# A change to a kernel

A Trainium2 kernel in raw Bass. Each change is traced through the code before it is run; then its result is given, and at the end why.

## The inputs

From the reference program:

~~~python
kernel_name = 'mk_decoder_preln_d1_seqx_r4_f9e012'
~~~

The reference program's inputs, by name, type and shape:

~~~text
x: float32 [1, 2048, 256]
ctx_1024: float32 [1, 1601, 256]
mask_BxSxS2_bf1: bool [1, 2048, 1601]
L0_attn_Wq: float32 [256, 256]
L0_attn_bq: float32 [256]
L0_attn_Wv: float32 [256, 256]
L0_attn_bv: float32 [256]
L0_attn_anomaly_matrix: float32 [256, 256]
L0_xattn_Wq: float32 [256, 256]
L0_xattn_Wkv: float32 [256, 512]
L0_xattn_Wo: float32 [256, 256]
L0_ffn_W1: float32 [4, 256, 1024]
L0_ffn_b1: float32 [4, 1024]
L0_ffn_W2: float32 [4, 1024, 256]
L0_ffn_b2: float32 [4, 256]
L0_ffn_Wg: float32 [256, 4]
L0_ffn_bg: float32 [4]
~~~

## The kernel

This version passes the check below. Parts that the changes do not touch are left out, as marked.

~~~python
from contextlib import ExitStack
import numpy as np
import concourse.bass as bass
from concourse import mybir
ALU = mybir.AluOpType
ACT = mybir.ActivationFunctionType
AX = mybir.AxisListType
F32 = mybir.dt.float32
F32R = mybir.dt.float32r
F16 = mybir.dt.float16
BF16 = mybir.dt.bfloat16
U8 = mybir.dt.uint8
I32 = mybir.dt.int32
U32 = mybir.dt.uint32
P = 128
N = 2048
D = 256
C = D // P
T = N // P
M = 1601
H = 4
HD = D // H
KB = 402
# ... lines 24 to 26 left out
NB = N // 512
E = 4
DF = 1024
FC = DF // P
EPS = 1e-5
PAD_BIAS = -3.38e38
MAX_CAP = 3.0e38
MASKED = 3.4e38
REGION = N + P
SPARE = E * REGION
REC = D + 4
# ... lines 38 to 43 stand in the diff
WE = 2 * C * DF
NG = -(-MC // 4)
XG = [range(4 * g, min(4 * g + 4, MC)) for g in range(NG)]
BANKS = {("x", 2, 2): 0, ("x", 2, 3): 1, ("xn",): 2, ("x", 3, 0): 0, ("xq",): 2, ("qs",): 2,
         ("x", 3, 1): 1, ("x", 3, 2): 2, ("s", 0): 0, ("x", 3, 3): 1, ("s", 1): 2, ("s", 2): 0,
         ("sum",): 2, ("s", 3): 0, ("o",): 1, ("x", 0, 0): 0, ("wo",): 1, ("x", 0, 1): 1,
         ("x", 0, 2): 0, ("x", 0, 3): 2, ("x", 1, 0): 1, ("x", 1, 1): 0, ("x3",): 2, ("x", 1, 2): 1,
         ("gate",): 2, ("x", 1, 3): 0, ("x", 2, 0): 1, ("x", 2, 1): 2, ("rank",): 0}
# ... lines 52 to 57 left out
def build(nc, io):
    with ExitStack() as ctx:
        emit(nc, io, ctx)
def emit(nc, io, ctx):
    def sb(name, shape, dt, on=None):
        return (on or ctx).enter_context(nc.sbuf_tensor(name, shape, dt))
    def sem(name):
        return ctx.enter_context(nc.semaphore(name))
# ... lines 66 to 69 left out
    scores = ctx.enter_context(nc.psum_tensor("scores", [P, 4, 512], F32))
    flip = ctx.enter_context(nc.psum_tensor("flip", [P, 3, 512], F32))
    self_out = flip[:, 2, :]
    cross_out = ctx.enter_context(nc.psum_tensor("cross_out", [P, 512], F32))
    ident = sb("ident", [P, P], F32)
    barrier = sb("barrier", [P, 4], F32)
    below = sb("below", [P, P], BF16)
    ones = sb("ones", [P, P], BF16)
    minus_half = sb("minus_half", [P, T], F32)
    plus_half = sb("plus_half", [P, T], F32)
    token = sb("token", [P, 1], F32)
    expert_w = sb("expert_w", [P, E], F32)
# ... lines 82 to 87 stand in the diff
    wo_cross = sb("wo_cross", [P, 2, C, D], F32R)
    region_base = sb("region_base", [P, E], F32)
    lane = sb("lane", [P, 1], F32)
    sixteenth = sb("sixteenth", [P, T], F32)
    block_no = sb("block_no", [P, 2, BLOCKS], F32)
    count = sb("count", [P, E], F32)
    over = sb("over", [P, E, T], F32)
    need = sb("need", [P, E], F32)
# ... lines 96 to 102 left out
    b1_row = sb("b1_row", [P, E * DF], F32, ffn)
    b2_row = sb("b2_row", [P, E * D], F32, ffn)
# ... lines 105 to 107 left out
    hidden = sb("hidden", [P, DF], F32, ffn)
    ht = sb("ht", [P, 2, FC, P], F32R, ffn)
    base_f = sb("base_f", [P, D], F32, ffn)
    out_f = sb("out_f", [P, 2, D], F32, ffn)
    who = sb("who", [P, RING, 1], U32, ffn)
    bs_f = sb("bs_f", [P, 6], F32, ffn)
    mv_f = sb("mv_f", [P, 2], F32, ffn)
    rs_f = sb("rs_f", [P, 2], F32, ffn)
# ... lines 116 to 122 stand in the diff
    biases_loaded = sem("biases_loaded")
    pro = ExitStack()
    w_raw = sb("w_raw", [P, 3, C, D], F32, pro)
    w_self = sb("w_self", [P, 3, 2, C, D], F32R, pro)
    x_all = sb("x_all", [P, T, D], F32, pro)
# ... lines 128 to 133 stand in the diff
    rstd_pro = sb("rstd_pro", [P, T], F32, pro)
    std_pro = sb("std_pro", [P, T], F32, pro)
    norm_eps = sb("norm_eps", [P, T], F32, pro)
    norm_inv = sb("norm_inv", [P, T], F32, pro)
    row_scale = sb("row_scale", [P, T], F32, pro)
    bq_col = sb("bq_col", [P, C], F32, pro)
    bv_row = sb("bv_row", [P, D], F32, pro)
    pro.close()
    keys_cross = sb("keys_cross", [P, 2, H, MP], F32R, keep)
    vals_cross = sb("vals_cross", [P, MC, H, 2, HD], F16, keep)
    pro2 = ExitStack()
    w2_raw = sb("w2_raw", [P, 4, C, D], F32, pro2)
    wk_dup = sb("wk_dup", [P, 2, C, H, 2, HD], F32R, pro2)
    wv_cross = sb("wv_cross", [P, 2, C, D], F32R, pro2)
    ctx_raw = sb("ctx_raw", [P, C, KB], F32, pro2)
    ctx_t = sb("ctx_t", [P, 2, C, MP], F32R, pro2)
    v_f32 = sb("v_f32", [P, MC, D], F32, pro2)
    v_max = sb("v_max", [P, 2, 4], F32, pro2)
    v_top = sb("v_top", [P, 2], F32, pro2)
    pro2.close()
# ... lines 154 to 161 stand in the diff
    mask_bias = sb("mask_bias", [P, MP], BF16, loop)
    exp_cross = sb("exp_cross", [P, 2, MP], F32, loop)
    ps_cross = sb("ps_cross", [P, 4, 2, 512], F16, loop)
    x1 = sb("x1", [P, D], F32, loop)
    x1_old = sb("x1_old", [P, D], F32, loop)
    xn = sb("xn", [P, D], F32, loop)
    xt = sb("xt", [P, 2, C, P], F32R, loop)
    qs = sb("qs", [P, H, 2, HD], F32R, loop)
# ... lines 170 to 209 left out
    pro_q_ready = sem("pro_q_ready")
    pro_q_hi = sem("pro_q_hi")
    pro_q_lo = sem("pro_q_lo")
    pro_u_ready = sem("pro_u_ready")
    u_hi_ready = sem("u_hi_ready")
    u_lo_ready = sem("u_lo_ready")
    u_stored = sem("u_stored")
# ... lines 217 to 222 stand in the diff
    cross_w_hi = sem("cross_w_hi")
    cross_w_lo = sem("cross_w_lo")
    ctx_loaded = sem("ctx_loaded")
    ctx_hi = sem("ctx_hi")
    ctx_lo = sem("ctx_lo")
    cross_k_ready = sem("cross_k_ready")
    cross_k_hi = sem("cross_k_hi")
# ... lines 230 to 234 left out
    norm_step = sem("norm_step")
# ... lines 236 to 316 left out
    b_loaded = sem("b_loaded")
# ... lines 318 to 337 left out
    def bank(use):
        return BANKS[use]
    GROUPS = N // 512
# ... lines 341 to 361 left out
    def _(sp):
        x_rows = io["x"].rearrange("(t p) d -> p t d", p=P)
        sp.dma_start(x_all[:, 0:4, :], x_rows[:, 0:4, :]).then_inc(x_rows_loaded[0], 16)
        for n, w in enumerate(("WqT", "WvT", "AT")):
            sp.dma_start(w_raw[:, n, :, :], io[w].rearrange("(c p) n -> p c n", p=P)).then_inc(self_w_loaded, 16)
        for g in range(1, 4):
            sp.dma_start(x_all[:, 4 * g:4 * g + 4, :], x_rows[:, 4 * g:4 * g + 4, :]).then_inc(x_rows_loaded[g], 16)
        sp.dma_start(bq_col[:, :], io["bq"].rearrange("(c p) -> p c", p=P), allow_slow_non_contiguous=True).then_inc(biases_loaded, 16)
        sp.dma_start(bv_row[:, :], bass.AP(io["bv"].tensor, 0, [[0, P], [1, D]])).then_inc(biases_loaded, 16)
        sp.dma_start(bg_row[:, :], bass.AP(io["bg"].tensor, 0, [[0, P], [1, E]])).then_inc(biases_loaded, 16)
        sp.dma_start(wg[:, :, :], io["Wg"].rearrange("(c p) e -> p c e", p=P)).then_inc(biases_loaded, 16)
        wkv = io["Wkv"].rearrange("(c p) n -> p c n", p=P)
        sp.dma_start(w2_raw[:, 0, :, :], wkv[:, :, 0:D]).then_inc(cross_w_loaded, 16)
        sp.dma_start(w2_raw[:, 1, :, :], wkv[:, :, D:2 * D]).then_inc(cross_w_loaded, 16)
        sp.dma_start(w2_raw[:, 2, :, :], io["xWq"].rearrange("(c p) n -> p c n", p=P)).then_inc(cross_w_loaded, 16)
        sp.dma_start(w2_raw[:, 3, :, :], io["Wo"].rearrange("(c p) n -> p c n", p=P)).then_inc(cross_w_loaded, 16)
# ... lines 378 to 381 left out
        ctx_v = io["ctxT"].rearrange("(c p) m -> p c m", p=P)
# ... lines 383 to 392 left out
        def loads_a(t):
            sp.dma_start(u_tile[:, :, :].bitcast(F32), u_dram[bass.ds(t, 1), :, :, :].rearrange("a p c s -> p (a c) s")).then_inc(u_loaded, 16)
        def loads_x(t):
            sp.dma_start(x_tile[:, :], io["x"][bass.ds(t * P, P), :]).then_inc(x_loaded, 16)
        def loads_m(t):
            sp.dma_start(mask_tile[:, :], io["mask"][bass.ds(t * P, P), :]).then_inc(mask_loaded, 16)
        w1_pieces = io["W1"].rearrange("e (q r) (s f) -> (e q) (r s) f", q=4, s=2)
        w2_pieces = io["W2"].rearrange("e (q r p) d -> (e q) p r d", q=4, p=P)
        def load_piece(t):
            sp.dma_start(w_piece[:, 0, :].bitcast(F32), w1_pieces[bass.ds(t, 1), :, :].rearrange("a p f -> p (a f)")).then_inc(piece_loaded, 16)
            sp.dma_start(w_piece[:, 1, :].bitcast(F32).rearrange("p (r d) -> p r d", r=2),
                         w2_pieces[bass.ds(t, 1), :, :, :].rearrange("a p r d -> p (a r) d")).then_inc(piece_loaded, 16)
        def keep_piece(t):
            for part, held in ((0, w_high), (1, w_piece)):
                sp.dma_start(w1_dram[part, bass.ds(t, 1), :, :].rearrange("a p f -> p (a f)"), held[:, 0, :].bitcast(F32)).then_inc(piece_kept, 16)
                sp.dma_start(w2_dram[part, bass.ds(t, 1), :, :].rearrange("a p f -> p (a f)"), held[:, 1, :].bitcast(F32)).then_inc(piece_kept, 16)
# ... lines 409 to 411 left out
        def pad_block(t):
            sp.wait_ge(pads_out, 16 * t)
            sp.dma_start(regions[bass.ds(t, 1), :, :, :].rearrange("a p e c -> p (a e) c"),
# ... lines 415 to 450 left out
            for part in range(2):
                sp.dma_start(whole[:, part, :, :], w2_parts[part, e, :, :, :].rearrange("q p f -> p q f")).then_inc(w2_loaded, 16)
        pad_block(T)
        sp.wait_ge(piece_kept, 64 * T)
        sp.wait_ge(scores_ready, 4 * T)
        load_w1(0)
        load_w1(1)
        sp.wait_ge(x1_ready, T)
        load_w1(2)
        load_w1(3)
        sp.dma_start(b1_row[:, :], bass.AP(io["b1"].tensor, 0, [[0, P], [1, E * DF]])).then_inc(b_loaded, 16)
        sp.dma_start(b2_row[:, :], bass.AP(io["b2"].tensor, 0, [[0, P], [1, E * D]])).then_inc(b_loaded, 16)
        sp.wait_ge(cross_scores_ready, 8 * T)
        for e in range(E - 1):
            load_w2(e)
        sp.wait_ge(cross_p_used, 16 * T)
        load_w2(E - 1)
        sp.wait_ge(spare_stored, 16 * E)
        sp.wait_ge(pads_out, 16 * (T + 1))
        sp.wait_ge(routed, 16 * T)
        sp.wait_ge(table_ready, 4)
        def load_rows(b, k):
            if k >= 1:
                sp.wait_ge(rows_loaded, 16 * b)
            row = sp.value_load(table[0:1, 0, bass.ds(b, 1)], min_val=0, max_val=XROWS - P)
            sp.dma_start(rows[:, k % RING, :], rows_dram[bass.ds(row, P), :]).then_inc(rows_loaded, 16)
        for b in range(2):
            load_rows(b, b)
# ... lines 479 to 487 left out
    def _(pool):
# ... lines 489 to 492 left out
        pool.memset(plus_half[:, :], 0.5).then_inc(constants_set, 1)
# ... lines 494 to 506 left out
                  allow_small_or_imprecise_dtypes=True).then_inc(constants_set, 1)
        pool.iota(block_no[:, 1, :], pattern=[[P, BLOCKS]], base=0, channel_multiplier=0,
                  allow_small_or_imprecise_dtypes=True).then_inc(constants_set, 1)
        pool.wait_ge(constants_set, 2)
        pool.affine_select(out=ident[:, :], in_=ident[:, :], compare_op=ALU.not_equal, fill=1.0, base=0,
                           pattern=[[-1, P]], channel_multiplier=1).then_inc(constants_set, 1)
        pool.affine_select(out=below[:, :], in_=below[:, :], compare_op=ALU.is_gt, fill=0.0, base=0,
                           pattern=[[1, P]], channel_multiplier=-1).then_inc(constants_set, 1)
# ... lines 515 to 520 stand in the diff
            pool.tensor_tensor(std_pro[:, cols], mv_pro[:, cols, 1], plus_half[:, cols], ALU.pow).then_inc(pro_powers, 1)
        pool.wait_ge(v_max_part, 4)
        pool.partition_all_reduce(v_max[:, 1, :], v_max[:, 0, :], P, bass.bass_isa.ReduceOp.max).then_inc(v_pool_step, 1)
        pool.wait_ge(prologue_done, 3)
        pool.memset(mask_bias[:, M:MP], PAD_BIAS).then_inc(padding_set, 1)
        pool.memset(pads[:, :], 0.0).then_inc(padding_set, 1)
        pool.wait_ge(padding_set, 2)
        pool.memset(pads[:, D:REC], NOBODY).then_inc(padding_set, 1)
# ... lines 529 to 532 left out
        def body(j, k):
# ... lines 534 to 539 left out
            if b:
# ... lines 541 to 547 left out
                pool.tensor_scalar(mask_bias[:, 0:M], mask_tile[:, :], -1.0, MASKED, ALU.add, ALU.mult).wait_op(constants_set, CONSTANTS, "sem-ge").then_inc(bias_ready, 1)
            if a:
                if b:
                    pool.wait_ge(coef_step, 2 * j)
                pool.tensor_copy(norm_col[:, :], norms[:, bass.ds(j, 1)]).wait_op(constants_set, CONSTANTS, "sem-ge").then_inc(norm_ready, 1)
            if a:
                pool.wait_ge(piece_hi, j + 1)
                pool.wait_ge(self_max, j + 1)
                pool.tensor_tensor(w_piece[:, :, :], w_piece[:, :, :].bitcast(F32), w_high[:, :, :].bitcast(F32),
                                   ALU.subtract).then_inc(piece_lo, 1)
            if c:
                pool.wait_ge(stats3, 2 * (j - 1))
                pool.tensor_tensor(rs3[:, 1:2], rs3[:, 0:1], minus_half[:, 0:1], ALU.pow).then_inc(rstd3, 1)
            if a:
                pool.wait_ge(stats1, 2 * j + 2)
                pool.tensor_tensor(rs1[:, 1:2], rs1[:, 0:1], minus_half[:, 0:1], ALU.pow).then_inc(rstd1, 1)
            if c:
# ... lines 565 to 568 left out
                pool.tensor_scalar(token[:, :], token[:, :], float(P), 1.0, ALU.add, ALU.mult).wait_op(constants_set, CONSTANTS, "sem-ge").then_inc(token_next, 1)
# ... lines 570 to 572 left out
                pool.indirect_dma_start(out=rows_dram[:, :], out_offset=bass.IndirectOffsetOnAxis(ap=dest_i[:, 0:1], axis=0),
                                        in_=record[:, :], in_offset=None).wait_op(constants_set, CONSTANTS, "sem-ge").then_inc(routed, 16)
        run_pipeline(pool, body)
        last_row = pool.to_reg(N - 1)
        def blocks(b, k):
            def norm(b, k):
                pool.wait_ge(f_eps, b + 1)
                pool.tensor_tensor(rs_f[:, 1:2], rs_f[:, 0:1], minus_half[:, 0:1], ALU.pow).then_inc(f_rstd, 1)
# ... lines 581 to 589 left out
            if k >= 1:
# ... lines 591 to 594 left out
                pool.indirect_dma_start(out=io["out"][:, :],
                                        out_offset=bass.IndirectOffsetOnAxis(ap=who[:, (k - 1) % RING, 0:1], axis=0),
# ... lines 597 to 600 left out
    def _(pe):
        def three(out, lhs, rhs, first=True, last=True):
            n = 0
            for c in range(C):
                for a, b in ((0, 0), (0, 1), (1, 0)):
                    mm = pe.matmul(out, lhs(a, c), rhs(b, c), start=(n == 0 and first), stop=(n == 3 * C - 1 and last))
                    n += 1
            return mm
# ... lines 609 to 619 left out
        def flip_x_pro(g):
            for c in range(C):
# ... lines 622 to 624 left out
                for n in range(4):
                    tr = pe.transpose(flip[:, c, n * P:(n + 1) * P], x_all[:, 4 * g + n, c * P:(c + 1) * P], ident[:, :])
# ... lines 627 to 647 left out
        for m in range(MC):
# ... lines 649 to 654 left out
            three(flip[0:rows, m % 2, 0:D], lambda a, c: ctx_t[:, a, c, m * P:m * P + rows],
                  lambda b, c: wv_cross[:, b, c, :]).then_inc(cross_v_ready, 1)
        for g in range(4):
            for h in range(H):
                if g:
                    pe.wait_ge(cross_k_lo, H * (g - 1) + h + 1)
                elif h < 2:
# ... lines 662 to 667 left out
        def self_scores(j, k, n):
# ... lines 669 to 672 left out
            elif k == 1:
# ... lines 674 to 676 left out
        def self_flip(j, k, g):
            use = ("s", g)
            if g % 2 == 0:
                pe.wait_ge(self_exp, 2 * j + g // 2 + 1)
            for n in range(4):
                m = 4 * g + n
                tr = pe.transpose(flip[:, bank(use), n * P:(n + 1) * P], exp_self[:, m * P:(m + 1) * P], ident[:, :])
            tr.then_inc(self_flipped, 1)
        def self_values(j, k, g):
            pe.wait_ge(self_p_lo, 4 * j + g + 1)
# ... lines 687 to 693 stand in the diff
            if h == 0 and half == 0:
                pe.wait_ge(qt_ready, j)
            if h == 0 and k < T:
                pe.wait_ge(self_exp, 2 * j + half + 1)
            if h > 0 or k >= T:
                pe.wait_ge(cross_max_ready if half else cross_max_half, 4 * (j - 1) + h)
            for n in (2 * half, 2 * half + 1):
                for part in range(2):
                    mm = pe.matmul(scores[:, n, 0:KB], qt[:, h, :], keys_cross[:, part, h, n * KB:(n + 1) * KB],
                                   start=(part == 0), stop=(part == 1))
            mm.then_inc(cross_scores_ready, 1)
        def cross_flip(j, k, h, g):
# ... lines 706 to 709 left out
            for n, m in enumerate(XG[g]):
                rows = P if m < MC - 1 else MLAST
                tr = pe.transpose(flip[0:rows, bank(use), n * P:(n + 1) * P], exp_cross[:, h % 2, m * P:m * P + rows], ident[:, :])
            tr.then_inc(cross_flipped, 1)
        def cross_values(j, k, h, g):
# ... lines 715 to 718 left out
            for n, m in enumerate(XG[g]):
# ... lines 720 to 722 left out
                mm = pe.matmul(cross_out[:, h * P:h * P + HD], ps_cross[0:rows, g, 1, n * P:(n + 1) * P],
                               vals_cross[0:rows, m, h, 0, :], start=False, stop=(m == MC - 1), skip_group_check=True)
            mm.then_inc(cross_p_used, 1)
        def small(use, j, k, ready, value, filled, work):
            pe.wait_ge(ready, value)
            work(flip[:, bank(use), :]).then_inc(filled, 1)
# ... lines 729 to 738 left out
        def gate(out):
            for c in range(C):
                mm = pe.matmul(out[:, 0:E], x3t[:, c, :], wg[:, c, :], start=(c == 0), stop=(c == C - 1))
            return mm
# ... lines 743 to 745 left out
        def body(j, k):
# ... lines 747 to 796 left out
            if a:
                if k == 1:
                    pe.wait_ge(self_p_lo, 4 * j)
                elif k > 0:
# ... lines 801 to 806 left out
            if a:
                if k == 1:
                    pe.wait_ge(qt_ready, j)
                elif k > 0:
# ... lines 811 to 915 left out
        def blocks(b, k):
            if k == 0:
                flip_x(0, 0)
            if k >= 1:
                for n in range(2):
                    pe.wait_ge(f_gelu, 2 * (b - 1) + n + 1)
                    for c in range(4):
                        f = 4 * n + c
                        tr = pe.transpose(flip[:, n, c * P:(c + 1) * P], hidden[:, f * P:(f + 1) * P], ident[:, :])
                    tr.then_inc(f_h_flipped, 1)
            if k < BLOCKS:
                off = pe.value_load(table[0:1, 3, bass.ds(b, 1)], min_val=0, max_val=(E - 1) * WE)
# ... lines 928 to 931 left out
                for n in range(2):
                    three(scores[:, n, :], lambda a, c: xt_f[:, a, c, :],
                          lambda p, c: w1s[:, bass.ds(off + (p * C + c) * DF + n * 512, 512)]).then_inc(f_h, 1)
            if k < BLOCKS - 1:
                flip_x(b + 1, k + 1)
            if k >= 1:
                if k == 1:
                    pe.wait_ge(w2_loaded, 32 * E)
                off2 = pe.value_load(table[0:1, 3, bass.ds(b - 1, 1)], min_val=0, max_val=(E - 1) * WE)
                if k >= 2:
                    pe.wait_ge(f_out, b - 1)
                for f in range(FC):
                    if f % 4 == 0:
                        pe.wait_ge(f_ht_lo, 2 * (b - 1) + f // 4 + 1)
                    for a, p in ((0, 0), (0, 1), (1, 0)):
                        mm = pe.matmul(cross_out[:, 0:D], ht[:, a, f, :], w2s[:, bass.ds(off2 + (p * FC + f) * D, D)],
                                       start=(f == 0 and a == 0 and p == 0), stop=(f == FC - 1 and a == 1))
                mm.then_inc(f_y, 1)
        run_blocks(pe, blocks)
    @block.scalar
    def _(act):
        def copy(out, in_, **kw):
            return act.activation(out, in_, ACT.Copy, **kw)
        act.wait_ge(self_w_loaded, 16 * 3)
        for n in range(3):
            copy(w_self[:, n, 0, :, :], w_raw[:, n, :, :]).then_inc(self_w_hi, 1)
        def u_hi(g):
            for o in range(C):
# ... lines 960 to 963 left out
                act.activation(u_out[:, :, o, :], out[:, :].rearrange("p (t s) -> p t s", t=4), ACT.Copy,
                               scale=1.0 / 16.0).then_inc(u_hi_ready, 1)
        def xt_hi_pro(g):
            for c in range(C):
# ... lines 968 to 971 left out
                copy(xt_pro[:, g % 2, 0, c, :], flip[:, c, :]).then_inc(pro_xt_hi, 1)
        xt_hi_pro(0)
        act.wait_ge(biases_loaded, 64)
        for g in range(GROUPS):
            for o in range(C):
                act.wait_ge(pro_q_ready, C * g + o + 1)
                act.activation(keys_self[:, 0, o, g * 512:(g + 1) * 512], scores[:, o, :], ACT.Identity,
                               bias=bq_col[:, o:o + 1]).then_inc(pro_q_hi, 1)
            if g < GROUPS - 1:
# ... lines 981 to 987 stand in the diff
                for dup in range(2):
                    copy(wk_dup[:, 0, :, :, dup, :], w2_raw[:, 0, :, :].rearrange("p c (h d) -> p c h d", h=H)).then_inc(cross_w_hi, 1)
                for n, w in ((1, wv_cross), (2, wq_cross), (3, wo_cross)):
                    copy(w[:, 0, :, :], w2_raw[:, n, :, :]).then_inc(cross_w_hi, 1)
            act.wait_ge(ctx_loaded, 16 * (g + 1))
            act.wait_ge(v_scale_step, 1)
            copy(ctx_t[:, 0, :, g * KB:min((g + 1) * KB, M)], ctx_raw[:, :, 0:min(KB, M - g * KB)]).then_inc(ctx_hi, 1)
        for m in range(MC):
# ... lines 996 to 998 left out
            copy(v_f32[0:rows, m, :], flip[0:rows, m % 2, 0:D]).then_inc(cross_v_copied, 1)
        act.wait_ge(u_stored, 16 * GROUPS)
        act.wait_ge(u_lo_ready, C * GROUPS)
        act.wait_ge(pro_v_lo, 4 * GROUPS)
        for g in range(4):
            for h in range(H):
                act.wait_ge(cross_k_ready, H * g + h + 1)
                copy(keys_cross[:, 0, h, g * KB:(g + 1) * KB], scores[:, h, 0:KB]).then_inc(cross_k_hi, 1)
                if g >= 2:
                    for m in value_chunks(H * (g - 2) + h):
                        act.wait_ge(v_scale_step, 4)
                        act.activation(vals_cross[:, m, :, 0, :], v_f32[:, m, :].rearrange("p (h d) -> p h d", h=H), ACT.Copy,
                                       scale=v_scale[:, 0:1]).then_inc(cross_v_hi, 1)
        copy(barrier[:, 0:1], ident[:, 0:1]).then_inc(prologue_done, 1)
        act.wait_ge(prologue_done, 3)
        def piece_high(j):
            act.wait_ge(piece_loaded, 32 * (j + 1))
            copy(w_high[:, :, :], w_piece[:, :, :].bitcast(F32)).then_inc(piece_hi, 1)
        def cross_hi(j, k, h, g):
            use = ("x", h, g)
            t = j - stage_of(use)
            act.wait_ge(cross_flipped, 16 * t + 4 * h + g + 1)
            if h + g + k > 3 + 0:
                pass
            w = len(XG[g]) * P
            rows = P if g < NG - 1 else MLAST
            if not (k == 1 and h == 0):
                act.wait_ge(cross_p_used, 16 * t + 4 * h + g - 3)
# ... lines 1027 to 1037 stand in the diff
                cross_hi(j, k, 2, 2)
            if b:
                act.wait_ge(xn_flipped, j)
                copy(xt[:, 0, :, :], flip[:, bank(("xn",)), 0:D].rearrange("p (c s) -> p c s", c=C)).then_inc(xt_hi, 1)
            if c:
                cross_hi(j, k, 2, 3)
            if a:
                piece_high(j)
            if b:
# ... lines 1047 to 1049 left out
                copy(qs[:, :, 0, :], flip[:, bank(("xq",)), 0:D].rearrange("p (h d) -> p h d", h=H)).then_inc(qs_hi, 1)
            if c:
                cross_hi(j, k, 3, 0)
            if b:
# ... lines 1054 to 1056 left out
                act.activation(qt[:, :, :], flip[:, bank(("qs",)), :].rearrange("p (h s) -> p h s", h=H), ACT.Copy,
                               scale=HD ** -0.5).then_inc(qt_ready, 1)
# ... lines 1059 to 1077 left out
            if c:
                act.wait_ge(o_flipped, j - 1)
                copy(ot[:, 0, :, :], flip[:, bank(("o",)), 0:D].rearrange("p (c s) -> p c s", c=C)).then_inc(ot_hi, 1)
# ... lines 1081 to 1091 left out
            if c:
# ... lines 1093 to 1095 left out
                copy(x3t[:, :, :], flip[:, bank(("x3",)), 0:D].rearrange("p (c s) -> p c s", c=C)).then_inc(x3t_ready, 1)
# ... lines 1097 to 1106 left out
        def self_exps(j, k, half):
# ... lines 1108 to 1113 left out
            act.activation(exp_self[:, half * N // 2:(half + 1) * N // 2].rearrange("p (n s) -> p n s", n=NB // 2),
                           scores[:, banks, :], ACT.Exp, bias=sneg[:, 0:1],
                           accum_out=sden[:, half:half + 1]).then_inc(self_exp, 1)
        def cross_exp(j, k, h, half):
# ... lines 1118 to 1122 left out
            act.activation(exp_cross[:, h % 2, cols], exp_cross[:, h % 2, cols], ACT.Exp, bias=xneg[:, h % 2, 1:2],
                           scale=-1.0, accum_out=xden[:, half, h:h + 1]).then_inc(cross_exp_ready, 1)
        run_pipeline(act, body)
        copy(barrier[:, 0:1], ident[:, 0:1]).then_inc(attention_done, 1)
        act.wait_ge(attention_done, 3)
        def blocks(b, k):
            def x_hi_f(b):
                act.wait_ge(f_x_flipped, b + 1)
                copy(xt_f[:, 0, :, :], self_out[:, 0:D].rearrange("p (c s) -> p c s", c=C)).then_inc(f_xt_hi, 1)
# ... lines 1132 to 1137 left out
            if k >= 1:
                for n in range(2):
# ... lines 1140 to 1142 left out
                    copy(ht[:, 0, 4 * n:4 * n + 4, :], flip[:, n, :].rearrange("p (c s) -> p c s", c=4)).then_inc(f_ht_hi, 1)
# ... lines 1144 to 1151 left out
    def _(dve):
        def low(out, full, hi):
            return dve.tensor_tensor(out, full, hi, ALU.subtract)
        def statistics_pro(g):
# ... lines 1156 to 1163 left out
            dve.tensor_scalar(var_eps[:, 4 * g:4 * g + 4], mv_pro[:, 4 * g:4 * g + 4, 1], EPS, None, ALU.add).then_inc(pro_var_ready, 1)
        def scale_rows(g):
            cols = slice(4 * g, 4 * g + 4)
            dve.wait_ge(pro_powers, 2 * g + 2)
            dve.scalar_tensor_tensor(out=norms[:, cols], in0=rstd_pro[:, cols], scalar=float(D) ** 0.5, in1=std_pro[:, cols],
                                     op0=ALU.mult, op1=ALU.mult).then_inc(norm_step, 1)
            dve.wait_ge(norm_step, 4 * g + 1)
            dve.tensor_scalar(norm_eps[:, cols], norms[:, cols], 1e-9, None, ALU.add).then_inc(norm_step, 1)
            dve.wait_ge(norm_step, 4 * g + 2)
            dve.reciprocal(norm_inv[:, cols], norm_eps[:, cols]).then_inc(norm_step, 1)
            dve.wait_ge(norm_step, 4 * g + 3)
            dve.tensor_tensor(row_scale[:, cols], norm_inv[:, cols], rstd_pro[:, cols], ALU.mult).then_inc(norm_step, 1)
            dve.wait_ge(norm_step, 4 * g + 4)
            for t in range(4 * g, 4 * g + 4):
                dve.tensor_scalar(x_all[:, t, :], x_all[:, t, :], mv_pro[:, t, 0:1], row_scale[:, t:t + 1],
                                  ALU.subtract, ALU.mult).then_inc(rows_scaled, 1)
        def xt_lo_pro(g):
            for c in range(C):
                dve.wait_ge(pro_xt_hi, C * g + c + 1)
                low(xt_pro[:, g % 2, 1, c, :], flip[:, c, :], xt_pro[:, g % 2, 0, c, :].bitcast(F32)).then_inc(pro_xt_lo, 1)
        def u_lo(g):
            for o in range(C):
                dve.wait_ge(u_hi_ready, C * g + o + 1)
                out = self_out if o == 0 else cross_out
                dve.scalar_tensor_tensor(out=u_out[:, :, C + o, :], in0=out[:, :].rearrange("p (t s) -> p t s", t=4),
                                         scalar=1.0 / 16.0, in1=u_out[:, :, o, :].bitcast(F32), op0=ALU.mult,
                                         op1=ALU.subtract).then_inc(u_lo_ready, 1)
        dve.memset(ctx_t[:, :, :, M:MP].bitcast(F32), 0.0).then_inc(v_scale_step, 1)
        statistics_pro(0)
        for n in range(3):
            if n == 1:
                scale_rows(0)
            dve.wait_ge(self_w_hi, n + 1)
# ... lines 1197 to 1205 stand in the diff
                cols = slice(g * 512, (g + 1) * 512)
                dve.scalar_tensor_tensor(out=keys_self[:, 1, o, cols], in0=scores[:, o, :], scalar=bq_col[:, o:o + 1],
                                         in1=keys_self[:, 0, o, cols].bitcast(F32), op0=ALU.add,
                                         op1=ALU.subtract).then_inc(pro_q_lo, 1)
            if g < GROUPS - 1:
                xt_lo_pro(g + 1)
            if g < GROUPS - 2:
                statistics_pro(g + 2)
            for n in range(4):
                dve.wait_ge(pro_v_ready, 4 * g + n - n % 2 + 2)
                if 4 * g + n >= 2:
                    dve.wait_ge(pro_v_hi, 4 * g + n - 1)
                    dve.wait_ge(pro_v_lo, 4 * g + n - 1)
                dve.tensor_tensor(v_tmp[:, n % 2, :], scores[:, 2 + n // 2, (n % 2) * D:(n % 2 + 1) * D], bv_row[:, :],
                                  ALU.add).then_inc(pro_v_biased, 1)
                if n % 2:
# ... lines 1222 to 1229 stand in the diff
            if g == 0:
                for dup in range(2):
                    dve.wait_ge(cross_w_hi, dup + 1)
                    for c in range(C):
                        op = low(wk_dup[:, 1, c, :, dup, :], w2_raw[:, 0, c, :].rearrange("p (h d) -> p h d", h=H),
                                 wk_dup[:, 0, c, :, dup, :].bitcast(F32))
                    if dup:
                        op.then_inc(cross_w_lo, 1)
            if g == 1:
                for n, w in ((1, wv_cross), (2, wq_cross), (3, wo_cross)):
                    dve.wait_ge(cross_w_hi, 2 + n)
                    low(w[:, 1, :, :], w2_raw[:, n, :, :], w[:, 0, :, :].bitcast(F32)).then_inc(cross_w_lo, 1)
            dve.wait_ge(ctx_hi, g + 1)
            cols = slice(g * KB, min((g + 1) * KB, M))
            low(ctx_t[:, 1, :, cols], ctx_raw[:, :, 0:min(KB, M - g * KB)], ctx_t[:, 0, :, cols].bitcast(F32)).then_inc(ctx_lo, 1)
        dve.wait_ge(u_stored, 16 * GROUPS)
        for g in range(4):
            for h in range(H):
                if g == 0:
                    dve.wait_ge(cross_v_copied, MC)
                    dve.tensor_reduce(v_max[:, 0, h:h + 1], v_f32[:, MC * h // H:MC * (h + 1) // H, :], AX.XY, ALU.max,
                                      apply_absolute_value=True).then_inc(v_max_part, 1)
                dve.wait_ge(cross_k_hi, H * g + h + 1)
                cols = slice(g * KB, (g + 1) * KB)
                low(keys_cross[:, 1, h, cols], scores[:, h, 0:KB], keys_cross[:, 0, h, cols].bitcast(F32)).then_inc(cross_k_lo, 1)
                if g == 1 and h == H - 1:
                    dve.wait_ge(v_pool_step, 2)
                    dve.tensor_reduce(v_top[:, 0:1], v_max[:, 1, :], AX.X, ALU.max).then_inc(v_top_ready, 1)
                    dve.wait_ge(v_top_ready, 1)
                    dve.tensor_scalar(v_top[:, 1:2], v_top[:, 0:1], 1e-30, 1.0 / V_TOP, ALU.max, ALU.mult).then_inc(v_scale_step, 1)
                    dve.wait_ge(v_scale_step, 2)
                    dve.tensor_copy(v_scale[:, 1:2], v_top[:, 1:2]).then_inc(v_scale_step, 1)
                    dve.reciprocal(v_scale[:, 0:1], v_top[:, 1:2]).then_inc(v_scale_step, 1)
                if g >= 2:
                    for m in value_chunks(H * (g - 2) + h):
                        dve.wait_ge(cross_v_hi, m + 1)
                        dve.wait_ge(v_scale_step, 4)
# ... lines 1267 to 1272 stand in the diff
        dve.wait_ge(prologue_done, 3)
        def cross_lo(j, k, h, g):
            use = ("x", h, g)
            t = j - stage_of(use)
            w = len(XG[g]) * P
            rows = P if g < NG - 1 else MLAST
            dve.wait_ge(cross_p_hi, 16 * t + 4 * h + g + 1)
# ... lines 1280 to 1286 stand in the diff
        def cross_max(j, k, h, half):
            dve.wait_ge(cross_scores_ready, 8 * (j - 1) + 2 * h + half + 1)
            if half == 0:
                if h == 0:
                    dve.wait_ge(bias_ready, j)
                if h >= 2 or k >= 2:
                    dve.wait_ge(cross_flipped, 16 * (j - 1) + 4 * (h - 1))
            else:
                dve.wait_ge(cross_max_half, 4 * (j - 1) + h + 1)
            cols = slice(2 * half * KB, 2 * (half + 1) * KB)
            dve.tensor_tensor_reduce(exp_cross[:, h % 2, cols].rearrange("p (n s) -> p n s", n=2),
                                     scores[:, 2 * half:2 * half + 2, 0:KB],
                                     mask_bias[:, cols].rearrange("p (n s) -> p n s", n=2), -1.0,
                                     xneg[:, h % 2, 0:1] if half else MAX_CAP, ALU.add, ALU.min,
                                     xneg[:, h % 2, half:half + 1]).wait_op(constants_set, CONSTANTS, "sem-ge").then_inc(cross_max_ready if half else cross_max_half, 1)
        def body(j, k):
# ... lines 1303 to 1307 left out
            if b:
                dve.wait_ge(xt_hi, j)
                low(xt[:, 1, :, :], flip[:, bank(("xn",)), 0:D].rearrange("p (c s) -> p c s", c=C),
# ... lines 1311 to 1316 left out
            if b:
                dve.wait_ge(qs_hi, j)
                low(qs[:, :, 1, :], flip[:, bank(("xq",)), 0:D].rearrange("p (h d) -> p h d", h=H),
                    qs[:, :, 0, :].bitcast(F32)).then_inc(qs_lo, 1)
            if a:
                part_max(j, k, 3)
                dve.wait_ge(max_part, 4 * j + 4)
                dve.tensor_reduce(sneg[:, 0:1], smax[:, :], AX.X, ALU.max, negate=True).then_inc(self_max, 1)
# ... lines 1325 to 1336 left out
            if c:
                dve.wait_ge(cross_exp_ready, 8 * (j - 1))
                dve.tensor_tensor(xcoef[:, 2, :], xden[:, 0, :], xden[:, 1, :], ALU.add).then_inc(o_step, 1)
                dve.wait_ge(o_step, 3 * (j - 1) - 2)
                dve.reciprocal(xcoef[:, 0, :], xcoef[:, 2, :]).then_inc(o_step, 1)
                dve.wait_ge(o_step, 3 * (j - 1) - 1)
                dve.tensor_scalar(xcoef[:, 1, :], xcoef[:, 0, :], v_scale[:, 1:2], None, ALU.mult).then_inc(o_step, 1)
# ... lines 1344 to 1347 left out
            if c:
                dve.wait_ge(cross_p_used, 16 * (j - 1))
                dve.tensor_reduce(o_tile[:, :, :], cross_out[:, :].rearrange("p (h two d) -> p h d two", h=H, two=2),
                                  AX.X, ALU.add).then_inc(o_summed, 1)
                dve.wait_ge(o_step, 3 * (j - 1))
                dve.wait_ge(o_summed, j - 1)
                dve.tensor_tensor(o_tile[:, :, :], o_tile[:, :, :],
                                  xcoef[:, 1, :].unsqueeze(2).broadcast_to([P, H, HD]), ALU.mult).then_inc(o_ready, 1)
# ... lines 1356 to 1359 left out
            if c:
                dve.wait_ge(ot_hi, j - 1)
                low(ot[:, 1, :, :], flip[:, bank(("o",)), 0:D].rearrange("p (c s) -> p c s", c=C),
                    ot[:, 0, :, :].bitcast(F32)).then_inc(ot_lo, 1)
            if a:
                dve.wait_ge(self_exp, 2 * j + 2)
                dve.tensor_tensor(ssum[:, :], sden[:, 0:1], sden[:, 1:2], ALU.add).then_inc(sum_ready, 1)
                dve.wait_ge(sum_ready, j + 1)
                dve.reciprocal(scoef[:, 0:1], ssum[:, :]).then_inc(coef_step, 1)
                dve.wait_ge(coef_step, 2 * j + 1)
                dve.wait_ge(norm_ready, j + 1)
                dve.tensor_tensor(scoef[:, 1:2], scoef[:, 0:1], norm_col[:, :], ALU.mult).then_inc(coef_step, 1)
            if b:
                cross_max(j, k, 1, 1)
            if c:
                dve.wait_ge(wo_ready, j - 1)
                dve.wait_ge(record_filled, j - 1)
                dve.tensor_tensor(record[:, 0:D], flip[:, bank(("wo",)), 0:D], record[:, 0:D], ALU.add).then_inc(x2_ready, 1)
# ... lines 1378 to 1382 left out
                dve.tensor_scalar(rs3[:, 0:1], mv3[:, 1:2], EPS, None, ALU.add).then_inc(stats3, 1)
            if b:
                cross_lo(j, k, 0, 0)
            if a:
# ... lines 1387 to 1391 left out
                dve.scalar_tensor_tensor(out=x1[:, :], in0=self_out[:, 0:D], scalar=scoef[:, 1:2], in1=x_tile[:, :],
                                         op0=ALU.mult, op1=ALU.add).then_inc(x1_ready, 1)
            if c:
                dve.wait_ge(rstd3, j - 1)
                dve.tensor_scalar(xn3[:, :], record[:, 0:D], mv3[:, 0:1], rs3[:, 1:2], ALU.subtract,
                                  ALU.mult).then_inc(xn3_ready, 1)
# ... lines 1398 to 1429 left out
            if a:
                dve.wait_ge(mean1, j + 1)
                dve.tensor_scalar(rs1[:, 0:1], mv1[:, 1:2], EPS, None, ALU.add).then_inc(stats1, 1)
            if b:
                cross_lo(j, k, 2, 1)
            if a:
                dve.wait_ge(rstd1, j + 1)
                dve.tensor_scalar(xn[:, :], x1[:, :], mv1[:, 0:1], rs1[:, 1:2], ALU.subtract, ALU.mult).then_inc(xn_ready, 1)
            if c:
                destination(j, k)
        def gates(j, k, part):
            def after(n):
                dve.wait_ge(gate_step, 6 * (j - 2) + n)
            if part == 0:
                dve.wait_ge(gate_ready, j - 1)
                dve.tensor_tensor(logits[:, :], flip[:, bank(("gate",)), 0:E], bg_row[:, :], ALU.add).then_inc(logits_ready, 1)
                dve.wait_ge(logits_ready, j - 1)
                dve.tensor_reduce(gsc[:, 0, 0:1], logits[:, :], AX.X, ALU.max).then_inc(gate_step, 1)
            elif part == 1:
                after(1)
                dve.scalar_tensor_tensor(out=gsc[:, 1, :], in0=logits[:, :], scalar=gsc[:, 0, 0:1], in1=expert_w[:, :],
                                         op0=ALU.is_equal, op1=ALU.mult).then_inc(gate_step, 1)
                after(2)
                dve.tensor_reduce(gsc[:, 2, 0:1], gsc[:, 1, :], AX.X, ALU.max).then_inc(gate_step, 1)
            else:
                after(3)
                dve.tensor_scalar(gsc[:, 3, 0:1], gsc[:, 2, 0:1], 0.0, float(E), ALU.is_equal, ALU.mult).then_inc(gate_step, 1)
                after(4)
                dve.tensor_tensor(gsc[:, 4, 0:1], gsc[:, 3, 0:1], gsc[:, 2, 0:1], ALU.add).then_inc(gate_step, 1)
# ... lines 1459 to 1464 left out
        def ranks(j, k):
            dve.wait_ge(rank_ready, j - 1)
            dve.tensor_tensor(rank_e[:, :], flip[:, bank(("rank",)), 0:E], seen[:, :], ALU.add).then_inc(rank_added, 1)
            dve.wait_ge(rank_added, j - 1)
            dve.tensor_tensor(seen[:, :], flip[:, bank(("rank",)), E:2 * E], seen[:, :], ALU.add).then_inc(rank_used, 1)
        def destination(j, k):
            dve.tensor_tensor_reduce(gsc[:, 5, :], rank_e[:, :], onehot[:, :], 1.0, 0.0, ALU.mult, ALU.add,
# ... lines 1472 to 1483 left out
        step(dve.tensor_tensor(count[:, :], seen[:, :], region_base[:, :], ALU.subtract))
        step(dve.tensor_tensor(over[:, :, :], count[:, :].unsqueeze(2).broadcast_to([P, E, T]), sixteenth[:, :].unsqueeze(1).broadcast_to([P, E, T]), ALU.is_gt))
        step(dve.tensor_reduce(need[:, :], over[:, :, :], AX.X, ALU.add))
        step(dve.tensor_copy(ends[:, 0:1], need[:, 0:1]))
        for e in range(1, E):
            step(dve.tensor_tensor(ends[:, e:e + 1], ends[:, e - 1:e], need[:, e:e + 1], ALU.add))
        step(dve.tensor_tensor(past[:, :, :], block_no[:, 0, :].unsqueeze(2).broadcast_to([P, BLOCKS, E]),
                               ends[:, :].unsqueeze(1).broadcast_to([P, BLOCKS, E]), ALU.is_ge))
        step(dve.tensor_reduce(tab[:, 0, :], past[:, :, :], AX.X, ALU.add))
        step(dve.tensor_tensor(past[:, :, :], past[:, :, :], need[:, :].unsqueeze(1).broadcast_to([P, BLOCKS, E]), ALU.mult))
        step(dve.tensor_reduce(tab[:, 1, :], past[:, :, :], AX.X, ALU.add))
        step(dve.scalar_tensor_tensor(out=tab[:, 2, :], in0=tab[:, 0, :], scalar=float(REGION), in1=block_no[:, 1, :],
                                      op0=ALU.mult, op1=ALU.add))
        step(dve.scalar_tensor_tensor(out=tab[:, 3, :], in0=tab[:, 1, :], scalar=-float(P), in1=tab[:, 2, :],
                                      op0=ALU.mult, op1=ALU.add))
        dve.tensor_copy(table[:, 0, :], tab[:, 3, :]).then_inc(table_ready, 1)
        for n, width in ((1, DF), (2, D), (3, WE)):
            step(dve.tensor_scalar(tab[:, 3 + n, :], tab[:, 0, :], float(E - 1), float(width), ALU.min, ALU.mult))
# ... lines 1502 to 1504 left out
        dve.wait_ge(b_loaded, 32)
        def statistics(b, k):
# ... lines 1507 to 1517 left out
            dve.tensor_scalar(rs_f[:, 0:1], mv_f[:, 1:2], EPS, None, ALU.add).then_inc(f_eps, 1)
        def normalise(b, k):
# ... lines 1520 to 1522 left out
            dve.tensor_scalar(xn_f[:, :], rows[:, k % RING, 0:D], mv_f[:, 0:1], rs_f[:, 1:2], ALU.subtract,
                              ALU.mult).then_inc(f_xn, 1)
        def blocks(b, k):
            def x_lo_f(b):
                dve.wait_ge(f_xt_hi, b + 1)
                low(xt_f[:, 1, :, :], self_out[:, 0:D].rearrange("p (c s) -> p c s", c=C),
# ... lines 1529 to 1535 left out
            if k >= 1:
                for n in range(2):
                    dve.wait_ge(f_ht_hi, 2 * (b - 1) + n + 1)
                    low(ht[:, 1, 4 * n:4 * n + 4, :], flip[:, n, :].rearrange("p (c s) -> p c s", c=4),
                        ht[:, 0, 4 * n:4 * n + 4, :].bitcast(F32)).then_inc(f_ht_lo, 1)
            if k < BLOCKS:
                off = dve.value_load(table[0:1, 1, bass.ds(b, 1)], min_val=0, max_val=(E - 1) * DF)
                for n in range(2):
# ... lines 1544 to 1546 left out
                    dve.tensor_tensor(hidden[:, n * 512:(n + 1) * 512], scores[:, n, :],
                                      b1_row[:, bass.ds(off + n * 512, 512)], ALU.add).then_inc(f_bias, 1)
# ... lines 1549 to 1554 left out
            if k >= 1:
                off2 = dve.value_load(table[0:1, 2, bass.ds(b - 1, 1)], min_val=0, max_val=(E - 1) * D)
                if k >= 2:
                    dve.wait_ge(f_out, b - 1)
                dve.tensor_tensor(base_f[:, :], rows[:, (k - 1) % RING, 0:D], b2_row[:, bass.ds(off2, D)],
                                  ALU.add).then_inc(f_base, 1)
# ... lines 1561 to 1564 left out
                dve.tensor_tensor(out_f[:, (k - 1) % 2, :], cross_out[:, 0:D], base_f[:, :], ALU.add).then_inc(f_out, 1)
        run_blocks(dve, blocks)
def kernel(**inputs):
# ... lines 1568 to 1573 left out
    laid_out = {
# ... lines 1575 to 1588 left out
        "b1": array("L0_ffn_b1"),
        "W2": array("L0_ffn_W2"),
        "b2": array("L0_ffn_b2"),
    }
    nc = _bacc.Bacc("TRN2", target_bir_lowering=False, num_devices=1)
    arrays, io = {}, {}
    for name, a in laid_out.items():
        arrays[name] = _np.ascontiguousarray(a)
        io[name] = nc.dram_tensor(name, arrays[name].shape, _mybir.dt.from_np(arrays[name].dtype), kind="ExternalInput").ap()
    io["out"] = nc.dram_tensor("out", (N, D), F32, kind="ExternalOutput").ap()
    build(nc, io)
    r = _run(nc, [arrays], core_ids=[0])
    return r.results[0]["out"].reshape(1, N, D)
~~~

## The check

Each version is built for the chip and then run in the instruction-level simulator with its race detector on. The run must end, and the outputs must be finite and agree with the reference within bounds. A version can fail by a data race, a semaphore race, a deadlock, NaN or inf, wrong values, a read of memory that it has not written, or a refusal by the build. The simulator fills memory that was never written with NaN and refuses most reads of bytes that still belong to an earlier tile.

## Change 1, to the kernel above

~~~diff
--- before.py
+++ after.py
@@ -38,6 +38,8 @@
 BLOCKS = T + E - 1
 XROWS = SPARE + E * P
 V_TOP = 4096.0
+SELF_TOP = 16384.0
+P_TOP = 16384.0
 XHALF = 2 * 512
 RING = 4
 NOBODY = 65536.0
@@ -82,6 +84,7 @@
     seen = sb("seen", [P, E], F32)
     norms = sb("norms", [P, T], F32)
     v_scale = sb("v_scale", [P, 2], F32)
+    self_scale = sb("self_scale", [P, 2], F32)
     bg_row = sb("bg_row", [P, E], F32)
     wg = sb("wg", [P, C, E], F32)
     wq_cross = sb("wq_cross", [P, 2, C, D], F32R)
@@ -116,7 +119,9 @@
     ffn.close()
     keep = ctx.enter_context(ExitStack())
     keys_self = sb("keys_self", [P, 2, C, N], F32R, keep)
-    vals_self = sb("vals_self", [P, T, 2, D], F32R, keep)
+    vals_self = sb("vals_self", [P, T, 2, D], F16, keep)
+    exp_self = sb("exp_self", [P, N], F32, keep)
+    ps_self = sb("ps_self", [P, 4, 2, 512], F16, keep)
     constants_set = sem("constants_set")
     s_wload = [sem(f"s_wload{i}") for i in range(8)]
     x_rows_loaded = [sem(f"x_rows_loaded{g}") for g in range(4)]
@@ -128,6 +133,7 @@
     xt_pro = sb("xt_pro", [P, 2, 2, C, 512], F32R, pro)
     u_out = sb("u_out", [P, 4, 2 * C, P], F32R, pro)
     v_tmp = sb("v_tmp", [P, 2, D], F32, pro)
+    v_bound = sb("v_bound", [P, 6], F32, pro)
     stats_pro = sb("stats_pro", [P, T, 6], F32, pro)
     mv_pro = sb("mv_pro", [P, T, 2], F32, pro)
     var_eps = sb("var_eps", [P, T], F32, pro)
@@ -154,8 +160,6 @@
     loop = ExitStack()
     u_tile = sb("u_tile", [P, 2 * C, P], F32R, loop)
     x_tile = sb("x_tile", [P, D], F32, loop)
-    exp_self = sb("exp_self", [P, N], F32, loop)
-    ps_self = sb("ps_self", [P, 3, 2, 512], F32R, loop)
     w_piece = sb("w_piece", [P, 2, 512], F32R, loop)
     w_high = sb("w_high", [P, 2, 512], F32R, loop)
     mask_tile = sb("mask_tile", [P, M], U8, loop)
@@ -217,6 +221,9 @@
     pro_v_ready = sem("pro_v_ready")
     pro_v_biased = sem("pro_v_biased")
     pro_v_hi = sem("pro_v_hi")
+    bound_step = sem("bound_step")
+    bound_summed = sem("bound_summed")
+    self_scale_step = sem("self_scale_step")
     pro_v_lo = sem("pro_v_lo")
     prologue_done = sem("prologue_done")
     cross_w_loaded = sem("cross_w_loaded")
@@ -515,6 +522,11 @@
         pool.memset(v_f32[:, MC - 1, :], 0.0).then_inc(v_pool_step, 1)
         pool.wait_ge(constants_set, CONSTANTS)
         for g in range(4):
+            if g == 1:
+                pool.wait_ge(bound_step, 1)
+                pool.partition_all_reduce(v_bound[:, 1:2], v_bound[:, 0:1], P, bass.bass_isa.ReduceOp.add).then_inc(bound_summed, 1)
+                pool.wait_ge(bound_summed, 1)
+                pool.tensor_tensor(v_bound[:, 2:3], v_bound[:, 1:2], plus_half[:, 0:1], ALU.pow).then_inc(bound_summed, 1)
             cols = slice(4 * g, 4 * g + 4)
             pool.wait_ge(pro_var_ready, g + 1)
             pool.tensor_tensor(rstd_pro[:, cols], var_eps[:, cols], minus_half[:, cols], ALU.pow).then_inc(pro_powers, 1)
@@ -687,7 +699,7 @@
             for n in range(4):
                 m = 4 * g + n
                 for a, b in ((0, 0), (0, 1), (1, 0)):
-                    mm = pe.matmul(self_out[:, 0:D], ps_self[:, g % 3, a, n * P:(n + 1) * P], vals_self[:, m, b, :],
+                    mm = pe.matmul(self_out[:, 0:D], ps_self[:, g, a, n * P:(n + 1) * P], vals_self[:, m, b, :],
                                    start=(m == 0 and a == 0 and b == 0), stop=(m == T - 1 and a == 1))
             mm.then_inc(self_p_used, 1)
         def cross_scores(j, k, h, half):
@@ -981,7 +993,9 @@
                 xt_hi_pro(g + 1)
             for n in range(4):
                 act.wait_ge(pro_v_biased, 4 * g + n + 1)
-                copy(vals_self[:, 4 * g + n, 0, :], v_tmp[:, n % 2, :]).then_inc(pro_v_hi, 1)
+                act.wait_ge(self_scale_step, 2)
+                act.activation(vals_self[:, 4 * g + n, 0, :], v_tmp[:, n % 2, :], ACT.Copy,
+                               scale=self_scale[:, 0:1]).then_inc(pro_v_hi, 1)
             u_hi(g)
             if g == 0:
                 act.wait_ge(cross_w_loaded, 64)
@@ -1027,11 +1041,9 @@
             copy(ps_cross[0:rows, g, 0, 0:w], flip[0:rows, bank(use), 0:w]).then_inc(cross_p_hi, 1)
         def self_hi(j, k, g):
             act.wait_ge(self_flipped, 4 * j + g + 1)
-            if g == 3:
-                act.wait_ge(self_p_used, 4 * j + 1)
-            elif k >= 1:
-                act.wait_ge(self_p_used, 4 * j if g == 0 else 4 * j + g - 3)
-            copy(ps_self[:, g % 3, 0, :], flip[:, bank(("s", g)), :]).then_inc(self_p_hi, 1)
+            if k >= 1:
+                act.wait_ge(self_p_used, 4 * j + g - 3)
+            copy(ps_self[:, g, 0, :], flip[:, bank(("s", g)), :], scale=P_TOP).then_inc(self_p_hi, 1)
         def body(j, k):
             a, b, c = k < T, 1 <= k <= T, k >= 2
             if c:
@@ -1197,9 +1209,22 @@
             low(w_self[:, n, 1, :, :], w_raw[:, n, :, :], w_self[:, n, 0, :, :].bitcast(F32)).then_inc(self_w_lo, 1)
             if n == 1:
                 xt_lo_pro(0)
+                dve.tensor_tensor_reduce(v_tmp[:, :, :].rearrange("p c n -> p (c n)"), w_raw[:, 1, :, :].rearrange("p c n -> p (c n)"),
+                                         w_raw[:, 1, :, :].rearrange("p c n -> p (c n)"), 1.0, 0.0, ALU.mult, ALU.add,
+                                         v_bound[:, 0:1]).then_inc(bound_step, 1)
                 statistics_pro(1)
         scale_rows(1)
         dve.wait_ge(biases_loaded, 64)
+        dve.tensor_reduce(v_bound[:, 3:4], bv_row[:, :], AX.X, ALU.max, apply_absolute_value=True).then_inc(bound_step, 1)
+        dve.wait_ge(bound_step, 2)
+        dve.wait_ge(bound_summed, 2)
+        dve.tensor_tensor(v_bound[:, 4:5], v_bound[:, 2:3], v_bound[:, 3:4], ALU.add).then_inc(bound_step, 1)
+        dve.wait_ge(bound_step, 3)
+        dve.tensor_scalar(v_bound[:, 5:6], v_bound[:, 4:5], 1e-30, 1.0 / SELF_TOP, ALU.max, ALU.mult).then_inc(bound_step, 1)
+        dve.wait_ge(bound_step, 4)
+        dve.reciprocal(self_scale[:, 0:1], v_bound[:, 5:6]).then_inc(self_scale_step, 1)
+        dve.tensor_scalar(self_scale[:, 1:2], v_bound[:, 5:6], 1.0 / P_TOP, None, ALU.mult).then_inc(self_scale_step, 1)
+        dve.wait_ge(self_scale_step, 2)
         for g in range(GROUPS):
             for o in range(C):
                 dve.wait_ge(pro_q_hi, C * g + o + 1)
@@ -1222,8 +1247,9 @@
                     for m in (n - 1, n):
                         dve.wait_ge(pro_v_hi, 4 * g + m + 1)
                         dve.wait_ge(pro_v_biased, 4 * g + m + 1)
-                        low(vals_self[:, 4 * g + m, 1, :], v_tmp[:, m % 2, :],
-                            vals_self[:, 4 * g + m, 0, :].bitcast(F32)).then_inc(pro_v_lo, 1)
+                        dve.scalar_tensor_tensor(out=vals_self[:, 4 * g + m, 1, :], in0=v_tmp[:, m % 2, :], scalar=self_scale[:, 0:1],
+                                                 in1=vals_self[:, 4 * g + m, 0, :], op0=ALU.mult,
+                                                 op1=ALU.subtract).then_inc(pro_v_lo, 1)
             if g < GROUPS - 2:
                 scale_rows(g + 2)
             u_lo(g)
@@ -1267,6 +1293,9 @@
                         dve.scalar_tensor_tensor(out=vals_cross[:, m, :, 1, :], in0=v_f32[:, m, :].rearrange("p (h d) -> p h d", h=H),
                                                  scalar=v_scale[:, 0:1], in1=vals_cross[:, m, :, 0, :], op0=ALU.mult,
                                                  op1=ALU.subtract).then_inc(cross_v_lo, 1)
+        dve.wait_ge(norm_step, 16)
+        dve.tensor_scalar(norms[:, :], norms[:, :], self_scale[:, 1:2], None, ALU.mult).then_inc(norm_step, 1)
+        dve.wait_ge(norm_step, 17)
         dve.wait_ge(cross_v_lo, MC)
         dve.wait_ge(cross_k_lo, 4 * H)
         dve.tensor_copy(barrier[:, 1:2], ident[:, 0:1]).then_inc(prologue_done, 2)
@@ -1280,7 +1309,8 @@
             low(ps_cross[0:rows, g, 1, 0:w], flip[0:rows, bank(use), 0:w], ps_cross[0:rows, g, 0, 0:w]).then_inc(cross_p_lo, 1)
         def self_lo(j, k, g):
             dve.wait_ge(self_p_hi, 4 * j + g + 1)
-            low(ps_self[:, g % 3, 1, :], flip[:, bank(("s", g)), :], ps_self[:, g % 3, 0, :].bitcast(F32)).then_inc(self_p_lo, 1)
+            dve.scalar_tensor_tensor(out=ps_self[:, g, 1, :], in0=flip[:, bank(("s", g)), :], scalar=P_TOP,
+                                     in1=ps_self[:, g, 0, :], op0=ALU.mult, op1=ALU.subtract).then_inc(self_p_lo, 1)
         def part_max(j, k, n):
             dve.wait_ge(scores_ready, 4 * j + n + 1)
             dve.tensor_reduce(smax[:, n:n + 1], scores[:, n, :], AX.X, ALU.max).then_inc(max_part, 1)
~~~

### Trace

1. The diff, hunk by hunk.
- Constants SELF_TOP and P_TOP, both 16384.
- `self_scale` [P, 2] F32 on ctx.
- `vals_self` becomes F16; `exp_self` and `ps_self` ([P, 4, 2, 512] F16) move to `keep`.
- `v_bound` [P, 6] F32 in `pro`.
- `exp_self` and `ps_self` leave `loop`.
- Semaphores `bound_step`, `bound_summed`, `self_scale_step`.
- Pool: all-reduce and square root of `v_bound` at g == 1.
- PE: self values read slot `g` instead of `g % 3`.
- ACT: the value copy takes a scale; `self_hi` uses slot `g`, a new wait and scale P_TOP.
- DVE: bound chain, scaled low parts, `norms` times `self_scale[:, 1:2]`, scaled `self_lo`.

2. The bound chain: can it stall? DVE emits bound_step = 1 at n == 1, before `scale_rows(1)`. Pool at g == 1 waits for 1, emits bound_summed 1 then 2, then goes on to pro_powers. DVE's `scale_rows(1)` needs pro_powers 4, which Pool gives after that. DVE then brings bound_step to 2, waits bound_summed 2, and steps 3 and 4 follow with waits. ACT waits `self_scale_step` 2 in the value copies; DVE raises it before its GROUPS loop. No cycle appears.

3. Operands of the chain. `v_tmp` serves as the discarded product; its next writer is DVE in the GROUPS loop, after bound_step 2 has been waited for. `w_raw[:, 1]` is only read. `v_bound` columns 0 to 5 are each written before they are read, with a wait between. Pool touches SBUF only. The rows are scaled to unit norm, so a projection is at most the Frobenius norm, plus max |bv|: values scaled by 16384 over that bound fit F16, as does exp times 16384.

4. The norms. Four `scale_rows` calls give norm_step 16; the added line waits 16, makes 17 and waits 17 before prologue_done. Pool reads `norms` only after prologue_done 3. 1/P_TOP and bound/SELF_TOP undo both scales. This is consistent.

5. Slots of `ps_self`. Trip j, group g needs group 4(j-1)+g used, that is count 4(j-1)+g+1 = 4j+g-3, the value now waited for when k >= 1. At j = 1, g = 0 that is 1; at j = 15, g = 3 it is 60. The first trip has four fresh slots. DVE's `self_lo` follows `self_p_hi`, and has one PSUM and one SBUF tensor input, which the Trainium skill's PSUM page allows. This closes.

6. Sizes in `keep`. Before: `keys_self` 2*2*2048*4 = 32768 and `vals_self` 32768. After: 32768, then 16*2*256*2 = 16384, 8192 for `exp_self` and 4*2*512*2 = 8192 for `ps_self`: still 65536. `pro` grows by about 32 bytes. So the base of `keys_cross`, and of `loop` after it, stays. Inside `loop`, 8192 + 12288 = 20480 bytes vanish ahead of `w_piece`, and everything after moves down.

7. What else lies on these bytes? `ffn.close()` comes directly before `keep`, so `ffn` and `keep` share a base. SP loads FFN weights early: `load_w1(0)` and `load_w1(1)` after scores_ready 4T. An expert's W1 is WE = 4096 floats, 16384 bytes, so two cover exactly `keys_self`. `load_w1(2)` and `load_w1(3)` after x1_ready T cover the next 32768 bytes: now `vals_self`, `exp_self`, `ps_self`. Is that still safe? x1 of the last tile is formed from `self_out` after all its matmuls, so all three are dead. It closes.

8. W2 next. The w2 experts 0 to 2 take 49152 bytes of `keys_cross` (2*4*1608*4 = 51456, with MP = 4*402) after cross_scores_ready 8T. The last waits cross_p_used 16T and runs to 65536, while `keys_cross` plus `vals_cross` (13*4*2*64*2 = 13312) end at 64768. So w2 reaches 768 bytes into `loop`, on `u_tile`. This agreement of loads and waits supports the layout; the declarations of the weight buffers are among the lines left out.

9. Then `b1_row` (E*DF*4 = 16384 bytes) lies at loop offsets 768 to 17152, and `b2_row` (4096) at 17152 to 21248. Both are started right after `sp.wait_ge(x1_ready, T)`, before the wait on cross_scores_ready. Before the change the loop buffers there were `u_tile` 0 to 2048, `x_tile` to 3072, `exp_self` to 11264 and `ps_self` to 23552: all dead at x1_ready T.

10. After the change: `u_tile` to 2048, `x_tile` to 3072, `w_piece` to 7168, `w_high` to 11264, `mask_tile` (1601 bytes) to about 12896, `mask_bias` (1608*2 = 3216) to about 16112, `exp_cross` (2*1608*4 = 12864) to about 28976. `w_piece` and `w_high` are dead because of `piece_kept` 64T. But `b1_row` now falls on `mask_tile`, all of `mask_bias` and the head of `exp_cross`, and `b2_row` on more of `exp_cross`.

11. Are these dead at x1_ready T? The body has a for k < T, b for 1 <= k <= T, c for k >= 2. The last tile's x1 comes from stage a at k = T-1. Its cross attention is stage b at k = T and c after it. There Pool's `mask_bias[:, 0:M]` tensor_scalar writes from `mask_tile`, DVE's `cross_max` reads `mask_bias` and writes `exp_cross`, ACT's `cross_exp` rewrites it, PE's `cross_flip` reads it. Tile T-2's heads in stage c also may still use `exp_cross`.

12. Does another wait hold SP back? Printed before the bias loads: pads, `piece_kept` 64T, `scores_ready` 4T, `x1_ready` T. None follows the last cross scores; that wait, cross_scores_ready 8T, comes after the bias loads. No consumer in the last cross trip waits on `b_loaded`; DVE waits for 32 only after the pipeline. Thus two DMA writes and four engines' accesses to the same bytes have no order.

13. Weighing. The prologue arithmetic, slots and semaphores hold. The moved buffers uncover a hazard in an unchanged load: the bias rows land on live cross-attention buffers, and wrong values would follow from the same bytes. The order is missing on every schedule, so the race detector is expected to meet it first. The remaining doubt is the unprinted part of the `ffn` layout.

Verdict before the run: it fails with a data race (chance of passing: 9 in 100).

### Result

The version failed with a data race.

~~~text
RaceCondition: Single-core race (core 0)
WRITE(b1_row) without proper synchronization with prior op READ(mask_bias) which is DVE instruction #1268, but this WRITE is only synchronized with DVE instructions through #1262. The current op is SDMA packets on HWDGE queue of SP (qSPDynamicHW) engines 0,1,2,3,4,5,6,7,8,9,10,11,12,13,14,15 (#192 on engine 0).
Prior Instruction I-7821 : DVE TENSOR_TENSOR_REDUCE_ADD_MIN wait:S[constants_set]>=15 out=[dt.float32@exp_cross_set:[[3216, 128], [1, 804]], dt.float32@xneg_set:[[4, 128], [1, 1]]] in=[dt.float32@scores_set:[[2048, 128], [512, 2], [1, 402]], dt.bfloat16@mask_bias_set:[[1608, 128], [1, 804]], 300000000000000000000000000000000000000, -1] isa_opcode=174 verify=True op_name=TENSOR_TENSOR_REDUCE_ADD_MIN rd1_en=True subdim=0 shape=CustomDveShape.TTSS imm2=0.0 row=2 perf_max=0 stateful=False 
Current Instruction I-226 :  SP DMACopy out=[dt.float32@b1_row_set:[[4096, 128], [1, 4096]]] in=[dt.float32@b1_set:[[0, 128], [1, 4096]]] queue=qSPDynamicHW mode=Copy oob_is_err=True cce_op=AluOpType.bypass single_packet=False ant_dge_precooked=True  update:S[b_loaded]+=16
~~~

## Trying a fix

Steps 9 to 12 found this: SP's write I-226 of `b1_row` has no order after DVE's `mask_bias` read I-7821, #1268; SP knows DVE through #1262. `b2_row` shares the slip. Both need `cross_p_used` 16 * T: `cross_scores_ready` 8 * T leaves `exp_cross` live.

~~~diff
--- before.py
+++ after.py
@@ -466,6 +466,4 @@
         load_w1(2)
         load_w1(3)
-        sp.dma_start(b1_row[:, :], bass.AP(io["b1"].tensor, 0, [[0, P], [1, E * DF]])).then_inc(b_loaded, 16)
-        sp.dma_start(b2_row[:, :], bass.AP(io["b2"].tensor, 0, [[0, P], [1, E * D]])).then_inc(b_loaded, 16)
         sp.wait_ge(cross_scores_ready, 8 * T)
         for e in range(E - 1):
@@ -473,4 +471,6 @@
         sp.wait_ge(cross_p_used, 16 * T)
         load_w2(E - 1)
+        sp.dma_start(b1_row[:, :], bass.AP(io["b1"].tensor, 0, [[0, P], [1, E * DF]])).then_inc(b_loaded, 16)
+        sp.dma_start(b2_row[:, :], bass.AP(io["b2"].tensor, 0, [[0, P], [1, E * D]])).then_inc(b_loaded, 16)
         sp.wait_ge(spare_stored, 16 * E)
         sp.wait_ge(pads_out, 16 * (T + 1))
~~~

The last value matmul follows the last flip of `exp_cross`, which follows the exponentials, the maxima and the bias mask, so count 16 * T covers every live byte under both rows. `b_loaded` still reaches 32, and DVE waits for it only after its pipeline, so no cycle arises. Sizes stay. The remaining risk is a left-out buffer between `b2_row` and `hidden` or an unseen fault in the prologue; neither seems likely. Chance of passing: 88 in 100.

The patched version passed the check.

The run confirms that the reported race is gone and that no second fault shows in the simulator; the patched version was not run on a chip. It cures the fault: the writes themselves now wait. What it gives up is the overlap of both bias loads with the last cross attention. "Both need" in the try is too strict: count 16 * T is enough, but by the offsets of step 10 both rows end at 21248, before the second half of `exp_cross` begins at about 22544, so the flips of the last head, which read that half, need not be over. `b1_row` must still come after that head's reads of `mask_bias`. Whether `b2_row` needed a later wait was not tested alone, and the bytes under each row rest on left-out declarations.

## Why change 1 failed

A load into a reused buffer must be ordered after the last access of whatever now lies there. Before the change the weaker wait `sp.wait_ge(x1_ready, T)` was enough because, by the reconstructed layout, self-attention buffers that were dead by then lay under both rows. The Trainium skill's overview says that engines synchronise only through semaphores and that unsynchronised access to one memory is a real hazard, so a chip could take bias floats as mask values.

The trace in hindsight. The forecast of the trace was right, and by the real cause. Steps 6 and 9 to 12 decided it: the space removed, the new place of `mask_bias`, and the missing wait on cross attention. The message settles the doubt in step 13 about the `ffn` layout as far as `b1_row` over `mask_bias`; the offsets of steps 8 to 10 remain reconstructed from left-out declarations, and `b2_row` over `exp_cross` was not reported.

Step 6 is inexact where it says that the base of `keys_cross` stays: it leaves out `self_scale`, 8 more bytes per partition on `ctx` ahead of both `ffn` and `keep`, which can shift these scopes together but not against each other. The patched version puts both loads behind the same waits, so the suspicion about `b2_row` is covered too, though no run isolates it.

To carry over. When buffers move between scopes that share addresses, recompute what lies under each early prefetch into the sharing scope, and check that the prefetch's wait covers the last access of the new occupant, even where the load line itself is unchanged.
